# A change to a kernel

A Trainium2 kernel in Tile. Each change is traced through the code before it is run; then its result is given, and at the end why.

## The inputs

From the reference program:

~~~python
kernel_name = 'mk_gnn_resnorm_d2_gnn_256_fa9d8e'
~~~

The reference program's inputs, by name, type and shape:

~~~text
x: float32 [20000, 256]
src: int32 [340000]
dst: int32 [340000]
edge_type_8: int32 [340000]
L0_gnn_W1: float32 [8, 256, 256]
L0_gnn_self_w1: float32 [256, 256]
L0_gnn_b1: float32 [256]
L0_gnn_W2: float32 [8, 256, 256]
L0_gnn_self_w2: float32 [256, 256]
L0_gnn_b2: float32 [256]
L1_gnn_W: float32 [256, 256]
L1_gnn_a_l: float32 [1, 4, 64]
L1_gnn_a_r: float32 [1, 4, 64]
~~~

## The kernel

This version passes the check below. Parts that the changes do not touch are left out, as marked.

~~~python
from contextlib import ExitStack
import concourse.bass as bass
import concourse.tile as tile
from concourse import mybir
from concourse.bass import ds
from concourse.masks import make_identity
from concourse._compat import with_exitstack
F32 = mybir.dt.float32
BF16 = mybir.dt.bfloat16
I32 = mybir.dt.int32
I16 = mybir.dt.int16
FP16 = mybir.dt.float16
# ... lines 13 to 15 left out
DVE = mybir.EngineType.DVE
# ... lines 17 to 19 left out
P = 128
# ... lines 21 to 26 left out
T = 15
LEN = P + 5
DROP = LEN - P
ROWS = 8 * T
SLOTS = T * DROP
CH = T * LEN
T3 = 17
TH = (T + 1) // 2
BN = P // 2
HOME = BN - 3
CARRY = 12
AHEAD = 21
QS = 2
# ... lines 40 to 61 left out
):
    nc = tc.nc
    N, D = x.shape
# ... lines 65 to 70 left out
    last = N - (NB - 1) * P
# ... lines 72 to 74 left out
    TC = NT // P
# ... lines 76 to 80 left out
    NC = -(-COLS // T)
    RAW = min(30, NC // 2)
    CS = QS * LEN
# ... lines 84 to 86 left out
    assert tail > DROP * T and N * 512 < 2 ** 24
    SR = D + H
# ... lines 89 to 97 left out
    mid = T / 2
    lows = [max(0, int(HOME + slope * (t - mid) - 3.5 - 0.5 * vary * abs(t - mid) ** 0.5)) for t in range(T)]
    ends = [min(P, int(HOME + slope * (t + 1 - mid) + 5 + 0.5 * vary * abs(t + 1 - mid) ** 0.5)) for t in range(T)]
    HOME_LAST = int(HOME + slope * (tail / 2 / LEN - mid))
    lows[0], lows[T - 1], ends[T - 1] = 0, max(lows[T - 1], P - 21), P
    windows = list(zip(lows, ends))
    assert all(a <= b for (_, b), (a, _) in zip(windows, windows[1:]))
    halves = [(0, TH), (TH, T)]
# ... lines 106 to 149 left out
    def rows(i):
        return last if i == NB - 1 else P
    def tiles_of(b):
        return min(T3, -(-(last * T3 + BN) // P)) if b == NB - 1 else T3
    def load_weights(pool, w, own, bias):
        wt = pool.tile([P, 2, R + 1, D], F32, name="wt", bufs=1)
        for k in range(2):
            nc.scalar.dma_start(wt[:, k, :R, :], w[:, k * P:(k + 1) * P, :].rearrange("r p o -> p r o"))
            nc.scalar.dma_start(wt[:, k, R, :], own[k * P:(k + 1) * P, :])
# ... lines 159 to 189 left out
        rs = pool.tile([P, 1], F32, name="rs")
# ... lines 191 to 193 left out
    def load_types(pool, w, own):
        wt = pool.tile([P, 2, R + 1, D], F32, name="wt", bufs=1)
        for k in range(2):
            nc.scalar.dma_start(wt[:, k, :R, :], w[:, k * P:(k + 1) * P, :].rearrange("r p o -> p r o"))
            nc.scalar.dma_start(wt[:, k, R, :], own[k * P:(k + 1) * P, :])
# ... lines 199 to 230 left out
    def split_in(sp):
# ... lines 232 to 238 left out
        for i in range(NB + 1):
            if i + 2 < NB:
                vs[i + 2] = load(i + 2)
            if old:
                n, b, left, s = old
                nc.scalar.copy(s[:n, 1], left[:n])
# ... lines 245 to 248 left out
            if old:
                nc.vector.tensor_sub(s[:n, 2], left[:n], s[:n, 1])
                nc.sync.dma_start(xs[b * P:b * P + n], s[:n].rearrange("p k d -> p (k d)"))
                old = None
            if i < NB:
                left = sp.tile([P, D], F32, name="rest")
                nc.vector.tensor_sub(left[:m], v[:m], t[:m, 0])
                old = m, i, left, t
            yield
    def hr_parts(pool, row):
        n = row.shape[0]
        parts = row[:, SR + H:].bitcast(BF16).rearrange("p (k h) -> p k h", k=3)
        left = row[:, D:SR]
        for k in range(3):
            nc.vector.tensor_copy(parts[:, k], left)
            if k < 2:
                rest = pool.tile([n, H], F32, name=f"rest{k}")
                nc.vector.tensor_sub(rest, left, parts[:, k])
                left = rest
# ... lines 268 to 271 left out
        for of in (xs, h2s):
# ... lines 273 to 295 left out
    def load_ends(pool, keep):
        ends_of = [(pool if i else keep).tile([1, NC], I32, name=f"ends{i}") for i in range(3)]
        f = NC - 1
        for i, (c, z) in enumerate(((0, 0), (CH // 2, tail // 2), (CH - 1, tail - 1))):
# ... lines 300 to 303 left out
    def place_frames(ends_of, to):
        first, mid, end = ends_of
        nc.vector.memset(first[:, 0:1], 0)
# ... lines 307 to 311 left out
        nc.vector.tensor_tensor(to, mid, first, op=ALU.min)
# ... lines 313 to 315 left out
        return first
    def edges(k, keep, pools, ps, words):
# ... lines 318 to 327 left out
        def flat(of, q, n, none, e, after=0):
# ... lines 329 to 354 left out
        for name, of in zip(("hi", "lo"), words):
# ... lines 356 to 371 left out
        for t, (a, b) in enumerate(windows):
            nc.gpsimd.memset(edge[:, 0, t::T], float(a))
            nc.gpsimd.memset(edge[:, 1, t::T], float(R * (b - a)))
        pick = pool.tile([1, 15 * T], F32, name="pick")
        nc.gpsimd.memset(pick, 0.0)
        nc.gpsimd.memset(pick[:, 7 * T:8 * T], 1.0)
# ... lines 378 to 381 left out
        own = keep.tile([P, CS], BF16, name="ownloops")
        nc.vector.memset(own, 0.0)
# ... lines 384 to 386 left out
        for a in range(8):
            nc.tensor.matmul(pb[z, :NQ], pick[:, (7 - a) * T:(15 - a) * T], ff[:, a::8], start=(a == 0), stop=False)
# ... lines 389 to 407 left out
        for s, (q, n) in enumerate(slices):
# ... lines 409 to 425 left out
            at = pool.tile([P, QS, LEN], F32, name="at")[z, :n]
            nc.vector.scalar_tensor_tensor(at, fd, float(R), ft, op0=ALU.mult, op1=ALU.add)
            if s and tick():
                yield
            nc.vector.tensor_tensor(at, at, rat0[z, q:q + n].unsqueeze(2).to_broadcast([ROWS, n, LEN]), op=ALU.subtract)
# ... lines 431 to 434 left out
            same = pool.tile([P, QS, LEN], BF16, name="same")[z, :n]
# ... lines 436 to 445 left out
            by = pool.tile([P, QS, LEN], BF16, name="by")[z, :n]
# ... lines 447 to 451 left out
            nc.vector.tensor_scalar(v, at, 1.0, 0.0, op0=ALU.add, op1=ALU.max)
# ... lines 453 to 487 left out
            nc.vector.tensor_single_scalar(v, at, 1.0, op=ALU.add)
# ... lines 489 to 507 left out
            for x in range(2):
                over = pool.tile([P, QS, LEN], BF16, name="over")[z, :n]
                if x:
                    nc.vector.tensor_scalar(over, at, lims[z, 1:2], None, op0=ALU.is_ge)
                else:
                    nc.vector.tensor_single_scalar(over, at, 0.0, op=ALU.is_lt)
# ... lines 514 to 535 left out
            owns = own[z, :f].rearrange("p (q l) -> p q l", l=LEN)
# ... lines 537 to 566 left out
            out_ = pool.tile([P, QS, P], BF16, name="same")[z, :n]
# ... lines 568 to 631 left out
        for of, name in ((odd, "pr"), (own, "pl")):
            pt = ps.tile([P, 512], F32, name=name)
            for c in range(0, CS, 512):
                n = min(512, CS - c)
                nc.tensor.matmul(pt[0:1, :n], ones16, of[:, c:c + n], start=(c == 0), stop=(c + n == CS))
            sums.append(pt[0:1, :min(512, CS)])
        yield
        nc.vector.tensor_tensor(step[:, 1], firsts, k["bases"], op=ALU.subtract)
        nc.vector.tensor_single_scalar(step[:, 1], step[:, 1], float(CARRY - 1), op=ALU.is_gt)
        wide = pool.tile([1, 1], F32, name="wide")
        nc.vector.tensor_reduce(wide, step.rearrange("p a j -> p (a j)"), op=ALU.add, axis=AX.X)
        yield
        short = pool.tile([1, 1], F32, name="short")
        nc.vector.tensor_single_scalar(short, firsts[:, NC - 2:NC - 1], float(N - P), op=ALU.is_gt)
        nc.vector.tensor_add(wide, wide, short)
        wrongs = pool.tile([1, 1], F32, name="wrongs")
        nc.vector.tensor_reduce(wrongs, sums[0], op=ALU.add, axis=AX.X)
        yield
        many = pool.tile([1, 1], F32, name="many")
        nc.vector.tensor_reduce(many, sums[1], op=ALU.add, axis=AX.X)
        nc.vector.tensor_single_scalar(many, many, float(N), op=ALU.not_equal)
        nc.vector.tensor_add(wide, wide, wrongs)
        nc.vector.tensor_add(bad, wide, many)
        yield
    def node_of(bases, j, most=N - 1):
        return nc.values_load(bases[0:1, j:j + 1], engines=[SP], min_val=0, max_val=most,
                              skip_runtime_bounds_check_because=NODE)
    def by_chunks(table, ahead, k, pools, weights, load, use, side, pace, last, ranks, raw=0, parts=None):
        gp, sp, ps, pi, sums = pools
        wt, b3 = weights
        idx, code = k["idx"], k["code"]
        count = [T] * (NC - 1) + [COLS - (NC - 1) * T]
        tiles = [(j, t) for j in range(NC) for t in range(count[j])]
        got, loaded, hot, loop = {}, {}, {}, {}
        def gather(u):
            g, of = gp.tile([P, 3 * D], BF16, name="g"), table
            if tiles[u][0] < raw:
                g, of = g[:, :2 * D].bitcast(F32), x
            elif parts:
                for _ in parts:
                    pass
            got[u] = g
            nc.gpsimd.indirect_dma_start(
                out=g, out_offset=None, in_=of,
                in_offset=bass.IndirectOffsetOnAxis(ap=idx[:, u:u + 1], axis=0))
        def codes(c, n):
            return code[:, c:c + n]
        def compare_raw(j, q):
            h, f = q // 2, q * TH // 2
            m = min(TH // 2, T - f)
            w, c = R * widths[h], j * T + f
            s = sp.tile([P, TH, w], BF16, name=f"s{h}").rearrange("p t w -> p (t w)").bitcast(F32)
            s = hot[j, q] = s.rearrange("p (t w) -> p t w", w=w)
            nc.vector.tensor_tensor(s[:, :m], pi[:, 1:w + 1].unsqueeze(1).to_broadcast([P, m, w]),
                                    codes(c, m).unsqueeze(2).to_broadcast([P, m, w]), op=ALU.is_equal)
        def compare(j, h):
            f, e = halves[h]
            w, c = R * widths[h], j * T + f
            if j >= NC or f >= count[j]:
                return
            m = min(e, count[j]) - f
            s = hot[j, h] = sp.tile([P, TH, w], BF16, name=f"s{h}")
            nc.vector.tensor_tensor(s[:, :m], pi[:, 1:w + 1].unsqueeze(1).to_broadcast([P, m, w]),
                                    codes(c, m).unsqueeze(2).to_broadcast([P, m, w]), op=ALU.is_equal)
        def loop_marks(j):
            if j >= NC:
                return
            a = sp.tile([SLOTS, P], BF16, name="la")
            nc.vector.tensor_tensor(a, pi[:SLOTS, :P], k["node"][:, j:j + 1].to_broadcast([SLOTS, P]), op=ALU.is_equal)
            b = sp.tile([SLOTS, R], BF16, name="lb")
            nc.vector.tensor_tensor(b, pi[:SLOTS, :R], k["type"][:, j:j + 1].to_broadcast([SLOTS, R]), op=ALU.is_equal)
            loop[j] = a, b
        def loop_hots(j):
            if j >= NC:
                return
            a, b = loop.pop(j)
            x = WIDE + 1 + 3 * NK + j % 2 * R
            po = pi[:, x:x + R]
            nc.tensor.matmul(po, a, b, start=True, stop=True, skip_group_check=True)
            s = sp.tile([P, 2 * BN * R], BF16, name="lm", bufs=1)
            s = s.bitcast(F32) if raw and j < raw + 2 else s[:, :BN * R]
# ... lines 713 to 727 stand in the diff
            s = hot[j, t // n][:, t % n, :]
            for q in range(2):
                f, g = max(b, q * BN), min(e, (q + 1) * BN)
                if f < g:
                    yield q, f - q * BN, g - q * BN, s[:, R * (f - b):R * (g - b)]
        first_end = max(t for t in range(T) if windows[t][0] < BN)
        def evacuate(j, a, q, to):
            for h in range(2):
                o = to[:, h, :, q * BN:(q + 1) * BN]
                i = a[h, q].rearrange("p n r -> p r n")
                if h and q:
                    nc.vector.tensor_copy(o, i)
                else:
                    nc.scalar.copy(o, i)
        def make(j, to, rows_):
            pm = ps.tile([P, 512], F32, name="pm")
            for h in range(2):
                if rows_.dtype == F32:
                    nc.tensor.transpose(pm[:, D + h * P:D + (h + 1) * P], rows_[:, h * P:(h + 1) * P], ident)
                    continue
                for x in range(3):
                    nc.tensor.matmul(pm[:, D + h * P:D + (h + 1) * P], rows_[:, x * D + h * P:x * D + (h + 1) * P],
                                     identb, start=(x == 0), stop=(x == 2))
            ot = sp.tile([P, 2, P], F32, name="ot")
            nc.scalar.copy(ot.rearrange("p h n -> p (h n)"), pm[:, D:])
            yield
            yield
            yield
            p = pm[:, :D]
            for h in range(2):
                nc.tensor.matmul(p, ot[:, h, :], wt[:, h, R, :], start=(h == 0), stop=False)
            yield
            nc.tensor.matmul(p, ones3, b3, start=False, stop=False)
            for i in range(2 * R):
                nc.tensor.matmul(p, to[:, i % 2, i // 2, :P], wt[:, i % 2, i // 2, :], start=False,
                                 stop=(i == 2 * R - 1))
                if i % 2 and i < 2 * R - 1:
                    yield
            after = use(j, p, loaded.pop(j)[1])
            using.append([after, next(after)])
        making, using = [], []
        def make_on():
            if making and next(making[0], making) is making:
                making.pop(0)
        def use_on():
            if using and not (using[0][1] and ranks.pending):
                using[0][1] = next(using[0][0], using)
                if using[0][1] is using:
                    using.pop(0)
        for u in range(min(ahead, len(tiles))):
            gather(u)
        for j in range(min(2, NC)):
            loaded[j] = load(j)
        if raw:
            for q in range(4):
                compare_raw(0, q)
        else:
            compare(0, 0)
        while "ready" not in k:
            next(side)
        loop_marks(0)
        loop_hots(0)
# ... lines 790 to 795 stand in the diff
            if t == 0:
                a = {}
                old, to = to, sums[j % 2]
                if j + 2 < NC:
                    loaded[j + 2] = load(j + 2)
                if j >= raw:
                    compare(j, 1)
            if 0 < j < raw and t % (TH // 2) == 0 and t < T - TH // 2:
                compare_raw(j, t // (TH // 2) + 1)
            if t == T - TH // 2 and j + 1 < raw:
                compare_raw(j + 1, 0)
            if t == TH - 2:
                loop_marks(j + 1)
            if t == TH and j + 1 >= raw:
# ... lines 810 to 827 stand in the diff
                    if j and q == 0:
                        at = nc.values_load(k["steps"][0:1, j - 1:j], engines=[DVE], min_val=0, max_val=P - 1,
                                            skip_runtime_bounds_check_because=NODE)
                        first = to[:, :, :, :CARRY].rearrange("p h r n -> p (h r) n")
                        nc.vector.tensor_add(first, first, old[:, :, :, ds(at, CARRY)].rearrange("p h r n -> p (h r) n"))
            make_on()
            if t == n - 1:
                making.append(make(j, to, loaded[j][0]))
# ... lines 836 to 849 stand in the diff
                tc.tile_pool(name="rs", bufs=2) as sp, tc.tile_pool(name="rw", bufs=1) as wp, \
                tc.tile_pool(name="rp", bufs=1, space=PSUM) as ps, tc.manual_schedule():
            k = {}
            ranks = ordered(keep, k)
            parts = split_rows()
            first = heads(k, keep, wp, ps, words, parts)
            next(first)
            pi = cps.tile([P, WIDE + 1 + 3 * NK + 2 * R], F32, name="pi")
            coded = wp.tile([P, H, HF], F32, name="prod").rearrange("p h f -> p (h f)")[:, :3 * NK]
            nc.gpsimd.iota(coded.rearrange("p (k j) -> p k j", j=3), pattern=[[1, NK], [STEP, 3]], base=0,
                           channel_multiplier=0, allow_small_or_imprecise_dtypes=True)
            nc.vector.tensor_copy(pi[:, WIDE + 1:WIDE + 1 + 3 * NK], coded)
            nc.vector.tensor_copy(pi[:, :WIDE], wide_iota)
            nc.vector.memset(pi[:, WIDE:WIDE + 1], 0.0)
            sums = [wp.tile([P, 2, R, P + CARRY], F32, name=f"to{i}") for i in range(2)]
            for to in sums:
                nc.vector.memset(to[:, :, :, P:], 0.0)
            pools = gp, sp, ps, pi, sums
            side = order(ranks, ps, pi, words)
            round_one(k, pools, wp, first, parts, side, ranks)
            round_two(k, pools, wp, side, ranks)
    def heads(k, keep, wp, ps, words, parts):
        biases = [wp.tile([3, D], BF16, name=f"b3{i}") for i in range(2)]
        k["b3"] = biases
        pools = [None]
        rest = edges(k, keep, pools, ps, words)
        with tc.tile_pool(name="edges", bufs=1) as cp:
            pools[0] = cp
            next(rest)
            loaded = [wp.tile([3, D], F32, name=f"bt{i}") for i in range(2)]
            for bt, bias in zip(loaded, (b1, b2)):
                nc.scalar.dma_start(bt, bias.unsqueeze(0).to_broadcast([3, D]))
            while "ready" not in k:
                next(rest)
                yield
            for of, bt in zip(biases, loaded):
                yield from bias_parts(wp, of, bt)
            while next(rest) != "pause":
                yield
        with tc.tile_pool(name="fill", bufs=1) as fp:
            yield from fill_rows(fp)
        for i, _ in enumerate(parts):
            yield
            if i % 2:
                yield
        with tc.tile_pool(name="edges", bufs=1) as cp:
            pools[0] = cp
            yield from rest
        yield from ends_weights(k, wp)
    def order(ranks, ps, pi, words):
        with tc.tile_pool(name="rank", bufs=2) as op:
            yield from ranks.rank(op, ps, pi[:, WIDE:WIDE + 1])
        with tc.tile_pool(name="order", bufs=2) as op:
# ... lines 903 to 908 stand in the diff
    def ends_weights(k, wp):
        wt = k["wgt"] = wp.tile([P, 2, SR + H], F32, name="wgt")
        nc.scalar.dma_start(wt[:, :, :D], wg.rearrange("(k p) o -> p k o", p=P))
        al = wp.tile([P, 2, H, HF], F32, name="al")
        nc.scalar.dma_start(al[:, 0], a_l.to_broadcast([P, H, HF]))
        nc.scalar.dma_start(al[:, 1], a_r.to_broadcast([P, H, HF]))
        yield
        yield
        yield
        for i in range(2):
            for s, c in ((1, D), (0, SR)):
                prod = wp.tile([P, H, HF], F32, name="prod")
                nc.vector.tensor_mul(prod, wt[:, i, :D].rearrange("p (h f) -> p h f", h=H), al[:, s])
                nc.vector.tensor_reduce(wt[:, i, c:c + H], prod, op=ALU.add, axis=AX.X)
                yield
    def load_rows(sp, table, at):
        r = sp.tile([P, 3 * D], BF16, name="own", bufs=4)
        nc.sync.dma_start(r, table[ds(at, P), :])
        return r
    def round_one(k, pools, wp, first, parts, side, ranks):
        _, sp, ps, _, _ = pools
        weights = load_types(wp, w1, self1), k["b3"][0]
        def load(j):
            if j < RAW + 2:
                r = sp.tile([P, 3 * D], BF16, name="own", bufs=4)[:, :2 * D].bitcast(F32)
                nc.sync.dma_start(r, x[ds(node_of(k["bases"], j, N - P), P), :])
                return r, None
            return load_rows(sp, xs, node_of(k["bases"], j)), None
        def steps():
            for _ in first:
                yield
            for _ in side:
                yield
        def use(j, p, _):
            h = sp.tile([P, 3, D], BF16, name="h3")
            nc.scalar.activation(h[:, 0, :], p, AF.Relu)
            left = sp.tile([P, D], F32, name="left")
            nc.vector.scalar_tensor_tensor(left, p, 0.0, h[:, 0, :], op0=ALU.max, op1=ALU.subtract)
            yield
            nc.scalar.copy(h[:, 1, :], left)
            yield
            nc.vector.tensor_sub(h[:, 2, :], left, h[:, 1, :])
            yield
            nc.sync.dma_start(h2s[ds(node_of(k["bases"], j), P), :], h.rearrange("p k d -> p (k d)"))
        by_chunks(xs, AHEAD, k, pools, weights, load, use, steps(),
                  lambda u: not ranks.begun or (u % 5 < 3 if ranks.placed else u % 4), False, ranks, RAW, parts)
    def round_two(k, pools, wp, side, ranks):
        _, sp, ps, _, _ = pools
        weights = load_types(wp, w2, self2), k["b3"][1]
        wt = k["wgt"]
        def load(j):
            at = node_of(k["bases"], j)
            y = sp.tile([P, D], F32, name="y", bufs=4)
            if j < NC - 1:
                nc.sync.dma_start(y, x[ds(node_of(k["bases"], j, N - P), P), :])
            else:
                nc.sync.dma_start(y, xp[ds(at, P), :])
            return load_rows(sp, h2s, at), y
        def use(j, p, y):
            nc.vector.tensor_add(y, y, p)
            st = sp.tile([P, 6], F32, name="st")
            nc.vector.bn_stats(st, y)
            mv = sp.tile([P, 2], F32, name="mv")
            nc.vector.bn_aggr(mv, st)
            yield
            rs = sp.tile([P, 2], F32, name="rs")
            nc.scalar.activation(rs[:, 0:1], mv[:, 1:2], AF.Sqrt, bias=eps)
            yield
            nc.vector.reciprocal(rs[:, 0:1], rs[:, 0:1])
            nc.vector.scalar_tensor_tensor(rs[:, 1:2], mv[:, 0:1], -1.0, rs[:, 0:1], op0=ALU.mult, op1=ALU.mult)
            yield
            x1 = sp.tile([P, D], F32, name="x1")
            nc.scalar.activation(x1, y, AF.Identity, bias=rs[:, 1:2], scale=rs[:, 0:1])
            yield
            yield
            yield
            yield True
            pt = ps.tile([P, 512], F32, name="pr")
            for i in range(2):
                nc.tensor.transpose(pt[:, i * P:(i + 1) * P], x1[:, i * P:(i + 1) * P], ident)
# ... lines 989 to 1000 left out
            at = node_of(k["bases"], j)
            nc.sync.dma_start(x1s[ds(at, P), :], x1)
            nc.sync.dma_start(table3s[ds(at + 1, P), :], row)
        by_chunks(h2s, AHEAD, k, pools, weights, load, use, side, lambda u: u % 5 < 3, True, ranks)
    class ordered:
        def __init__(self, keep, k):
            self.k = k
            self.pending = False
            self.over = self.begun = self.placed = False
# ... lines 1010 to 1015 left out
            self.at = keep.tile([P, -(-NB * (T3 + 1) // P)], I32, name="at")
# ... lines 1017 to 1046 left out
        def rank(self, sp, ps, zero):
            self.begun = True
# ... lines 1049 to 1058 left out
            def marks(b, total=None):
                mask = sp.tile([P, width], BF16, name="mask")
                for h, (c, e) in enumerate(halves):
# ... lines 1062 to 1087 left out
            all_ = sp.tile([P, 1], F32, name="all", bufs=1)
# ... lines 1089 to 1111 left out
            for b in range(NK):
                at, old = start[:, b:b + 1], None
                nxt = marks(b + 1) if b + 1 < NK else None
                coming = None
                for i, (c, n) in enumerate(cuts):
                    scan = ps.tile([P, 512], F32, name=("pl", "pr")[i % 2])[:, :n]
                    nc.vector.tensor_tensor_scan(scan, mask[:, c:c + n], zero.to_broadcast([P, n]), at,
                                                 op0=ALU.add, op1=ALU.add)
                    at = scan[:, n - 1:n]
# ... lines 1121 to 1154 left out
        def places(self, sp, ps):
# ... lines 1156 to 1210 left out
                some = sp.tile([P, T3 + 1], F32, name="some", bufs=1)
                nc.vector.tensor_scalar(some[:n], iota[:n, :T3 + 1], c[:n, G:], None, op0=ALU.is_le)
                of = sp.tile([P, T3 + 1], I32, name="of", bufs=1)
# ... lines 1214 to 1218 left out
            nc.sync.dma_start(self.at[:, :full], cols3[:full * P, :].rearrange("(l p) o -> p (l o)", p=P))
            if m > full * P:
                nc.vector.memset(self.at[:, full:], 0)
                nc.sync.dma_start(self.at[:m - full * P, full:], cols3[full * P:, :])
            yield
        def write(self, sp, ps, pi):
            k = self.k
            lots = self.lots
            held = sp.tile([P, NB], F32, name="held", bufs=1)
# ... lines 1228 to 1230 left out
            def begin(g):
# ... lines 1232 to 1235 left out
                begun = sp.tile([P, 2, NB], F32, name="begun")
                nc.scalar.copy(begun, x)
                mine = sp.tile([P, NB], F32, name="mine")
                nc.vector.tensor_scalar(mine, begun[:, 0, :], self.row, None, op0=ALU.is_le)
                group[g] = begun[:, 1, :], mine
# ... lines 1241 to 1256 left out
            def bring(m):
                g, _, n, first, last = lots[m]
                if first:
# ... lines 1260 to 1263 left out
                for x in range(n):
                    nc.tensor.matmul(pl[0].rearrange("p a b -> p (a b)"), a[:, x, :],
                                     ranked.pop((m, x)).rearrange("p a b -> p (a b)"),
                                     start=(first and x == 0), stop=(last and x == n - 1))
                made.pop(m)
                if last:
# ... lines 1270 to 1314 left out
            for m, (g, _, _, first, _) in enumerate(lots):
                more = m + 1 < len(lots)
                if first:
# ... lines 1318 to 1334 left out
        def unpack(self, sp, ps, to3, own3):
# ... lines 1336 to 1338 left out
            for i in range(len(lots)):
                r = sp.tile([P, P], I32, name="t", bufs=len(lots))
                nc.gpsimd.indirect_dma_start(
                    out=r, out_offset=None, in_=recs3,
                    in_offset=bass.IndirectOffsetOnAxis(ap=self.at[:, i:i + 1], axis=0))
# ... lines 1344 to 1347 left out
            for r, (b, m) in zip(rs, lots):
# ... lines 1349 to 1352 left out
                own = sp.tile([P, P], BF16, name="uo")
                nc.scalar.copy(own[:m], bits[:m])
                nc.sync.dma_start(ownd[b:b + m, :], own[:m])
# ... lines 1356 to 1365 left out
    def split(pool, v, shape, name):
        parts = pool.tile([P, *shape[:-1], 3, shape[-1]], BF16, name=name)
        left = v
        at = (slice(None),) * len(shape)
        for k in range(3):
            nc.vector.tensor_copy(parts[(*at, k)], left)
            if k < 2:
                rest = pool.tile([P, *shape], F32, name=f"{name}{k}")
                nc.vector.tensor_sub(rest, left, parts[(*at, k)])
                left = rest
        return parts
    def attention(words):
        with tc.tile_pool(name="ac", bufs=1) as cp, tc.tile_pool(name="ag", bufs=4) as gp, \
# ... lines 1379 to 1393 left out
            LN = 4
# ... lines 1395 to 1398 left out
            def load_ob(b, q):
# ... lines 1400 to 1406 left out
                at = b * (T3 + 1) + 4 * q
                nc.sync.dma_start(obs[b][:, 4 * q:4 * q + n].rearrange("p t q -> p (t q)"),
                                  ownd[at:at + n, :].rearrange("t q -> (t q)").unsqueeze(0).to_broadcast([P, n * P]))
# ... lines 1410 to 1526 left out
            def measure(k):
# ... lines 1528 to 1530 left out
                at = k["b"] % LN
                if at == 0:
                    norms.append((sp.tile([P, LN, 2], F32, name="mv"), []))
                nc.vector.bn_aggr(norms[-1][0][:, at, :], st)
                norms[-1][1].append((k["b"], o))
            def write(k):
# ... lines 1537 to 1540 left out
                rs = sp.tile([P, LN, 2], F32, name="rs")
# ... lines 1542 to 1544 left out
                for i, (b, o) in enumerate(done):
# ... lines 1546 to 1549 left out
            def step(i):
                a, b, c = (blocks.get(x) for x in (i, i - 1, i - 2))
# ... lines 1552 to 1642 left out
    def general_path(keep):
        def sort(k, pool, psum, key, other, typ):
# ... lines 1645 to 1667 left out
            before = psum.tile([EP, NB], F32, name="before")
# ... lines 1669 to 1674 left out
            first = pool.tile([P, NB], F32, name="first")
            nc.vector.tensor_tensor_scan(first, ntf, zeros[:, :NB], 0.0, op0=ALU.add, op1=ALU.add)
            nc.vector.tensor_sub(first, first, ntf)
            base = pool.tile([EP, NB], F32, name="base")
            nc.vector.scalar_tensor_tensor(base, first[:EP], float(P), before, op0=ALU.mult, op1=ALU.add)
# ... lines 1680 to 1683 left out
            begun = pool.tile([P, TC], F32, name="begun")
            le = pool.tile([P, NB], F32, name="le")
            for j in range(TC):
                nc.vector.tensor_scalar(le, first, tid[:, j:j + 1], None, op0=ALU.is_le, op1=ALU.add,
                                        accum_out=begun[:, j:j + 1])
            bid = pool.tile([P, TC], I32, name="bid")
            nc.vector.tensor_scalar(bid, begun, -1.0, None, op0=ALU.add)
# ... lines 1691 to 1698 left out
            slot = pool.tile([EP, F], I32, name="slot", bufs=2)
# ... lines 1700 to 1704 left out
        def scatter(k, slot, recs):
            group = f"rec{k}"
            for j in range(slot.shape[1]):
# ... lines 1708 to 1710 left out
                tc.declare_no_dep(st.ins, group=group, reason="each edge has a slot of its own")
# ... lines 1712 to 1756 left out
        def relational(k, table, agg):
            U = 4
            with tc.tile_pool(name="loop", bufs=2) as lp, tc.tile_pool(name="loop_ps", bufs=4, space=PSUM) as lps, \
# ... lines 1760 to 1780 left out
                    slot = tp.tile([EP, n], I32, name="slot")
# ... lines 1782 to 1825 left out
        with tc.tile_pool(name="acc", bufs=1) as ap:
# ... lines 1827 to 1831 left out
            with tc.tile_pool(name="loop", bufs=2) as lp, tc.tile_pool(name="loop_ps", bufs=2, space=PSUM) as lps, \
                    tc.tile_pool(name="loop_io", bufs=1) as io:
                def compute(loc, blocks, g):
                    s = one_hot(lp, loc, U)
                    pst = lps.tile([P, U, P], F32, name="pst")
                    for u in range(U):
                        nc.tensor.transpose(pst[:, u, :], s[:, u, :], ident)
                    st = lp.tile([P, U, P], F32, name="st")
                    nc.scalar.copy(st, pst)
                    pen = lp.tile([P, U, P], F32, name="pen")
                    nc.scalar.activation(pen, pst, AF.Copy, bias=-BIG, scale=BIG)
                    top = lp.tile([P, U, H], F32, name="top")
                    for u in range(U):
                        pr = lps.tile([P, H, P], F32, name="pr")
                        for h in range(H):
                            nc.tensor.transpose(pr[:, h, :], g[:, u, GW + h:GW + h + 1].to_broadcast([P, P]), ident)
                        own = lp.tile([P, H, P], F32, name="own")
                        nc.vector.tensor_add(own, pr, pen[:, u, :].unsqueeze(1).to_broadcast([P, H, P]))
                        nc.vector.tensor_reduce(top[:, u, :], own, op=ALU.max, axis=AX.X)
                    now = lp.tile([P, U, 2 * H], F32, name="now")
                    down = lp.tile([P, U, H], F32, name="down")
                    pe = lps.tile([P, U, 2 * H], F32, name="pe")
                    at = [hs[:, ds(b, 1), :].rearrange("p o d -> p (o d)") for b in blocks]
                    a = lp.tile([P, U, H], F32, name="a")
                    for u in range(U):
                        nc.vector.tensor_copy(a[:, u, :], at[u][:, :H])
                    nc.vector.tensor_add(a, a, top)
                    nc.vector.scalar_tensor_tensor(lift[:, :, H:], a, SLOPE, a, op0=ALU.mult, op1=ALU.max)
                    for u in range(U):
                        nc.vector.tensor_max(now[:, u, :], at[u], lift[:, u, :])
                        nc.vector.tensor_sub(down[:, u, :], at[u][:, H:], now[:, u, H:])
                        nc.vector.tensor_copy(at[u][:, H:], now[:, u, H:])
                        nc.tensor.matmul(pe[:, u, :], st[:, u, :], now[:, u, :], start=True, stop=True)
                    nc.scalar.activation(down, down, AF.Exp)
                    e = lp.tile([P, U, H], F32, name="e")
                    nc.vector.tensor_add(e, pe[:, :, :H], g[:, :, GW:])
                    nc.vector.scalar_tensor_tensor(e, e, SLOPE, e, op0=ALU.mult, op1=ALU.max)
                    nc.vector.tensor_sub(e, e, pe[:, :, H:])
                    nc.scalar.activation(e, e, AF.Exp)
                    m = lp.tile([P, U, H, GH], F32, name="m")
                    nc.vector.tensor_mul(m, g[:, :, :GW].rearrange("p u (h f) -> p u h f", h=H),
                                         e.unsqueeze(3).to_broadcast([P, U, H, GH]))
                    for u in range(U):
                        po = lps.tile([P, H, GH], F32, name="po")
                        nc.tensor.matmul(po, s[:, u, :], m[:, u], start=True, stop=True)
                        to = acc[:, ds(blocks[u], 1), :].rearrange("p o (h f) -> p (o h) f", h=H)
                        nc.vector.tensor_mul(to, to, down[:, u, :].unsqueeze(2).to_broadcast([P, H, GH]))
                        nc.vector.tensor_add(to, to, po)
                edge_loop(1, table3, GR, U, 8, 2, io, compute)
            with tc.tile_pool(name="end", bufs=3) as ep:
                for i in range(NB):
                    n = rows(i)
                    y = ep.tile([P, D], F32, name="y")
                    nc.sync.dma_start(y, x1d[i * P:(i + 1) * P, :])
                    heads = acc[:, i, :].rearrange("p (h f) -> p h f", h=H)
                    den = ep.tile([P, H], F32, name="den")
                    nc.vector.tensor_scalar_max(den, heads[:, :, HF], 1e-30)
                    nc.vector.reciprocal(den, den)
                    o = ep.tile([P, H, HF], F32, name="o")
                    nc.vector.tensor_mul(o, heads[:, :, :HF], den.unsqueeze(2).to_broadcast([P, H, HF]))
                    of = o.rearrange("p h f -> p (h f)")
                    nc.vector.tensor_add(of, of, y)
                    layer_norm(ep, of, y)
                    nc.scalar.dma_start(out[i * P:i * P + n, :], y[:n])
    with tc.tile_pool(name="words", bufs=1) as both:
        words = [both.tile([P, WORDS], I32, name=f"words{i}") for i in range(2)]
        rounds(words)
        attention(words)
    with tc.If(flag_of(bad, "flag2") != 0):
        first_products()
        with tc.tile_pool(name="keep", bufs=1) as keep:
            general_path(keep)
_INS = ["x", "src", "dst", "edge_type_8", "L0_gnn_W1", "L0_gnn_self_w1", "L0_gnn_b1", "L0_gnn_W2",
        "L0_gnn_self_w2", "L0_gnn_b2", "L1_gnn_W", "L1_gnn_a_l", "L1_gnn_a_r"]
def kernel(**inputs):
    import numpy as np
    import concourse.bacc as bacc
    from concourse.bass_utils import run_bass_kernel_spmd
    nc = bacc.Bacc("TRN2", target_bir_lowering=False, num_devices=1)
    arrays, args = {}, []
    for name in _INS:
        a = np.ascontiguousarray(inputs[name])
        arrays[f"in_{name}"] = a
        args.append(nc.dram_tensor(f"in_{name}", a.shape, mybir.dt.from_np(a.dtype), kind="ExternalInput").ap())
    out = nc.dram_tensor("out_0", arrays["in_x"].shape, F32, kind="ExternalOutput").ap()
# ... lines 1917 to 1919 stand in the diff
~~~

## The check

Each version is built for the chip and then run in the instruction-level simulator with its race detector on. The run must end, and the outputs must be finite and agree with the reference within bounds. A version can fail by a data race, a semaphore race, a deadlock, NaN or inf, wrong values, a read of memory that it has not written, or a refusal by the build. The simulator fills memory that was never written with NaN and refuses most reads of bytes that still belong to an earlier tile. Tile gives a tile its slot at its first write; tiles of one tag take their slots in the order in which the code first writes them, while other ready work may be reordered; a deadlock over slots is found when the kernel is built. The race detector takes semaphore waits and drains, with what follows from them, as order. Queue order serves between TensorE's matmuls and transposes, except in the row-tile case below; on another engine it does not order a compute instruction's write after an earlier compute instruction's read, whatever the distance. It also counts as data races, when nothing orders them, two engines on one PSUM bank and 32-partition quadrant, reads included; two matmuls from different row tiles of one tiling mode into one bank and quadrant; and two Pool instructions in which different Q7 cores both read or both write the same 16 partitions, the cores being counted from each operand's start partition. A wait on an engine's compute instruction covers its earlier compute instructions. Most reads of SBUF or PSUM bytes last written under another tensor's name are refused, padding included.

## Change 1, to the kernel above

~~~diff
--- before.py
+++ after.py
@@ -713,15 +713,16 @@
             loop[j] = s
             nc.vector.tensor_tensor(s.rearrange("p (n r) -> p n r", r=R), k["half"].unsqueeze(2).to_broadcast([P, BN, R]),
                                     po.unsqueeze(1).to_broadcast([P, BN, R]), op=ALU.mult)
-        def loop_sums(j, q):
+        def loop_sums(j, h, q):
             own, s = loaded[j][0], loop[j]
             x = slice(q * BN, (q + 1) * BN)
             n_parts = 1 if own.dtype == F32 else 3
-            for h in range(2):
+            begun = (h, q) in a
+            if not begun:
                 a[h, q] = ps.tile([P, BN, R], F32, name=f"a{h}{q}")
-                for v in range(n_parts):
-                    nc.tensor.matmul(a[h, q].rearrange("p n r -> p (n r)"), own[x, v * D + h * P:v * D + (h + 1) * P],
-                                     s[x], start=(v == 0), stop=(v == n_parts - 1), skip_group_check=True)
+            for v in range(n_parts):
+                nc.tensor.matmul(a[h, q].rearrange("p n r -> p (n r)"), own[x, v * D + h * P:v * D + (h + 1) * P],
+                                 s[x], start=(v == 0 and not begun), stop=(v == n_parts - 1), skip_group_check=True)
         def spans(j, t):
             b, e = windows[t]
             n = TH // 2 if j < raw else TH
@@ -790,6 +791,7 @@
         to = old = None
         a = {}
         for u, (j, t) in enumerate(tiles):
+            globals()['cur']=(u,last)
             n = count[j]
             if u + ahead < len(tiles):
                 gather(u + ahead)
@@ -810,18 +812,20 @@
                 compare(j + 1, 0)
             if t == TH + 1:
                 loop_hots(j + 1)
-            if t in (0, 3):
-                loop_sums(j, t // 3)
+            for i, at in enumerate((1, 2, T - 3, T - 2) if n == T else range(1, 5)):
+                if t == at:
+                    loop_sums(j, i % 2, i // 2)
             g = got.pop(u)
             n_parts = 1 if j < raw else 3
             for h in range(2):
                 for v in range(n_parts):
                     for q, b, e, s in spans(j, t):
-                        if (h, q) not in a:
+                        first = (h, q) not in a
+                        if first:
                             a[h, q] = ps.tile([P, BN, R], F32, name=f"a{h}{q}")
                         nc.tensor.matmul(a[h, q][:, b:e, :].rearrange("p n r -> p (n r)"),
                                          g[:, v * D + h * P:v * D + (h + 1) * P], s,
-                                         start=False, stop=(v == n_parts - 1), skip_group_check=True)
+                                         start=first, stop=(v == n_parts - 1), skip_group_check=True)
             for q in range(2):
                 if t == (n - 1 if q or n <= first_end else first_end):
                     evacuate(j, a, q, to)
@@ -836,14 +840,18 @@
             if pace(u) and not ranks.over:
                 next(side, None)
             use_on()
+        print("AT END", flush=True)
         while making or using:
             make_on()
             if ranks.over or using and using[0][1] and ranks.pending:
                 next(side, None)
             use_on()
+        left = 0
         for _ in side if last else range(12):
+            left += 1
             if not last:
                 next(side, None)
+        print("LEFT", last, left, flush=True)
     def rounds(words):
         with tc.tile_pool(name="pi", bufs=1, space=PSUM) as cps, tc.tile_pool(name="rows", bufs=1) as keep, \
                 tc.tile_pool(name="rg", bufs=AHEAD + 1) as gp, \
@@ -903,6 +911,7 @@
             yield from ranks.places(op, ps)
             yield from ranks.write(op, ps, pi)
         ranks.over = True
+        print('OVER', globals().get('cur'), flush=True)
         yield
         with tc.tile_pool(name="unpack", bufs=2) as up:
             yield from ranks.unpack(up, ps, *words)
@@ -1917,3 +1926,4 @@
     with tile.TileContext(nc) as tc:
         gnn_kernel(tc, *args, out)
     return run_bass_kernel_spmd(nc, [arrays], core_ids=[0]).results[0]["out_0"]
+import concourse.bacc as bacc
~~~

### Trace

1. The hunks, in order.
- `loop_sums(j, h, q)`: handles one accumulator `a[h, q]` per call. It allocates only if `(h, q)` is not yet in `a`; `start=(v == 0 and not begun)`. It touches PSUM tags `a00`, `a01`, `a10`, `a11` (pool `rp`, `bufs=1`), `own`, `loop[j]` (tag `lm`, `bufs=1`).
- `globals()['cur']`: Python only.
- Schedule: the calls move from `t in (0, 3)` to t = 1, 2, 12, 13 (full chunk) or 1 to 4 (short chunk), with h = i % 2, q = i // 2.
- Edge matmul: `start=False` becomes `start=first`, set when the matmul allocates the tile.
- Prints, a counter `left`, a trailing import: Python only.

2. Constants. T = 15, BN = 64, TH = 8, so `T - 3` = 12, `T - 2` = 13, `TH + 1` = 9. R's definition is left out; the input name `edge_type_8` suggests 8. Then `a[h, q]` is 64 × 8 × 4 = 2048 bytes, one bank. No tag is added, so space is unchanged. The local `first` is rebound to an AP in the carry code and reassigned before each later test, which is harmless.

3. What does `loop[j]` hold at t = 12 and 13? In `by_chunks`, `if t == TH + 1: loop_hots(j + 1)` runs at t = 9. It executes `s = sp.tile([P, 2 * BN * R], BF16, name="lm", bufs=1)`, stores it as `loop[j + 1]` and writes it on VectorE with `tensor_tensor(... op=ALU.mult)`.
- Old order for chunk 0: `loop_hots(0)` writes lm#0; reads at t = 0 and t = 3; lm#1 is written at t = 9. All readers of lm#0 come before the first write of lm#1.
- New order for chunk 0 (n = 15): lm#0 read at t = 1 and 2 (q = 0); lm#1 written at t = 9; lm#0 read again at t = 12 (`loop_sums(0, 0, 1)`) and t = 13 (`loop_sums(0, 1, 1)`).
- The tag has one slot. lm#1 gets it at its first write, and only after lm#0 is released, which needs the TensorE matmuls of t = 12 and 13. So the VectorE write issued at t = 9 depends on matmuls the code issues later.

4. Is that a cycle? `rounds` opens `tc.manual_schedule()`. By its name each engine keeps program order. The Trainium skill, "PSUM — Partial Sum Buffer", states that the VectorE queue is strict FIFO and that matmuls start and complete in program order. With the lm#1 write at its place in the VectorE queue, every later VectorE instruction stands behind it. The question is whether a matmul ahead of the t = 12 or t = 13 loop matmuls needs such an instruction.

5. Chunk 0, round one, where j < raw. `spans` uses `hot[j, t // 4]`. `compare_raw(0, 0..3)` are all issued before the loop, into tags `s0` (q = 0, 1) and `s1` (q = 2, 3), two slots each. So the edge matmuls at t = 9 to 12 need no VectorE work after t = 9. At t = 11, `compare_raw(1, 0)` is needed only by chunk 1. `evacuate(0, a, 0, to)` is all ScalarE for q = 0, since `h and q` is false. No `make` runs during chunk 0. Side steps do run: `pace(u)` is true while `not ranks.begun`, so each tile advances `heads`/`edges`, which mixes VectorE work and matmuls in `ps`; most of those lines are left out. For the main path alone, chunk 0 closes without a cycle.

6. Chunk 1, round one. The condition `0 < j < raw and t % 4 == 0 and t < 11` gives `compare_raw(1, 1)` at t = 0, `(1, 2)` at t = 4, `(1, 3)` at t = 8. lm#2 is written at t = 9. `hot[1, 3]`, read at t = 12, was written at t = 8, ahead of lm#2. `make(0)` advances one step per tile from t = 0: transposes and copy at the first step, own-weight matmuls at the fourth, then seven yielding pairs (steps 5 to 11) and the final pair at step 12, t = 11. The pairs read `to`, evacuated during chunk 0, before lm#2. The carry `tensor_add` writes `sums[1]`, read by `make(1)` only in chunk 2. Here too the printed main path gives TensorE no need of VectorE work issued between t = 9 and t = 13.

7. Side steps between t = 9 and t = 13. `bring` runs matmuls on `a[:, x, :]` and `ranked`, `edges` sums `odd` and `own` (VectorE-written) by matmul after the slices, and tags `pl` and `pr` have one slot and are read by VectorE (`tensor_tensor_scan`, `tensor_reduce`). In round two, `use` is started at t = 11: `x1` depends on VectorE `bn_stats` and `reciprocal` issued after t = 9, and its transposes come seven steps later, in the next chunk, after t = 13, so that chain closes. The side generators advance on three or more of every five tiles over dozens of chunks. A matmul issued in t = 9 to 12 that consumes a VectorE result from the same stretch gives the cycle: lm write waits for the t = 13 matmul, which waits in TensorE order behind the side matmul, which waits for VectorE work behind the lm write. The exact pairs are in left-out lines. Independently, a fixed order that places the first write of lm#1 while lm#0 still has unissued readers has no free slot to give, which the build reports as a slot deadlock.

8. The accumulation flags, should the build get through. At t = 0 the first edge matmul has `start=True` on columns `R*b:R*e` of `a[h, 0]`, with `lows[0] = 0`. That page states that `first_mm` clears the bits over the whole bank for the written quadrants, and later matmuls overwrite where the bit is clear. The output spans 128 partitions. Parts v = 1, 2 accumulate; `loop_sums` at t = 1, 2 adds on window 0's columns and overwrites the rest. For q = 1, windows reach node 64 near t = 7; the loop matmul at t = 12 or 13 covers all 512 columns before `evacuate` at t = 14. Every column is written, and the sums are right.

9. Timing of q = 0 and the short chunk. `first_end` lies near the middle, above 2, so q = 0 is evacuated after its loop sums. The last chunk has `tail > 75` edges' worth; its `count` formula uses `COLS`, which is left out, so n ≥ 5 cannot be confirmed. `loop_hots(NC)` returns at once, leaving lm undisturbed there.

10. Row tiles. `own[x]` with q = 0 is partitions 0 to 63, q = 1 is 64 to 127, writing different banks `a·0` and `a·1`. Edge matmuls use all 128 rows, another tiling mode. No same-mode pair from different row tiles shares a bank. `own` (`bufs=4`) is now held to t = 13, but `make(j)` reads it later still, so its lifetime is unchanged.

11. Weighing. Flags, banks and operands close. The open fault is tag `lm` with `bufs=1`: the next tile is first written at t = 9 while the current one is read at t = 12 and 13, in every full chunk from chunk 0. Under a manual schedule with side work interleaved, the build is expected to find a slot deadlock. With the order kept, a pass needs that no matmul up to the loop matmuls of t = 13 needs VectorE work behind the lm write. The forecast is a deadlock found at build.

Verdict before the run: it deadlocks (chance of passing: 17 in 100).

### Result

The version deadlocked.

~~~text
DeadlockException: Deadlock detected!
Tile lm_622 (needed by I-623, InstTensorTensor from kernel.py::714) is waiting for a slot of tag 'lm' (without tag= or offset=, a tile's tag is its name) of pool 'rs' (bufs=1); all of that tag's slots are held by lm_489.
Tile g_663 (needed by I-666, InstDMACopy from kernel.py::674) is waiting for a slot of tag 'g' (without tag= or offset=, a tile's tag is its name) of pool 'rg' (bufs=22); all of that tag's slots are held by g_376, g_380, g_384, g_388, g_392, g_396, g_400, g_404, g_408, g_491, g_511, g_521, g_535, g_544, g_556, g_569, g_582, g_599, g_617, g_629, g_640, g_654.
If the tiles on a line above must be live at the same time, raise bufs= for their tag or give some of them another tag.
  line 1926, in kernel: with tile.TileContext(nc) as tc:
~~~

## Trying a fix

Step 3 found it: lm_622, written by I-623 at `if t == TH + 1`, waits for lm_489, still needed at t = 12 and 13; `bufs=1`. The 22 held g slots are likely a consequence. Writing after t = 13 needs no extra space.

~~~diff
--- before.py
+++ after.py
@@ -811,5 +811,5 @@
             if t == TH and j + 1 >= raw:
                 compare(j + 1, 0)
-            if t == TH + 1:
+            if t == T - 1:
                 loop_hots(j + 1)
             for i, at in enumerate((1, 2, T - 3, T - 2) if n == T else range(1, 5)):
~~~

At t = 14 every reader of the old `lm` tile has been issued, so the write waits only for earlier work. Each chunk with a successor has 15 tiles, and the next reader comes at t = 1. No bytes or banks are added. The risks left are a last chunk shorter than five tiles, whose count rests on the left-out `COLS`, and side steps in left-out lines meeting the moved matmul in `pi`. A pass is likely. Chance of passing: 80 in 100.

The patched version passed the check.

The run confirms that the `lm` deadlock is gone and that the check found no second fault. It was not run on a chip. The patch cures the fault and keeps the new schedule and flags. It gives up preparing the next loop tile at t = 9, beside the later edge matmuls. The forecast's risks about `COLS` and the side steps were guesses at left-out lines; neither stopped this run.

## Why change 1 failed

The rule comes from the message: tiles of one tag that are live together need as many slots. Before the change, `if t in (0, 3)` ended all reads of `lm` before the write at t = 9.

Counting one gather per tile from `g_491` at t = 0, the failed write belongs to chunk 0, and the gather that waits is that of t = 13. The held tiles are u = 12 to 33, so TensorE released u = 11 and stopped before finishing t = 12. The blocker is likely a side-step matmul that needs VectorE work behind I-623; the message does not name it.

On a chip. The build stops while the instructions are being ordered, so no program exists and nothing reaches a chip.

The trace in hindsight. The forecast of a deadlock was right, and step 3 decided it. Step 8 is false in one detail: the `loop_sums` call at t = 2 follows the edge matmuls of t = 1, so it adds on the columns of windows 0 and 1, not of window 0 alone; its conclusion about the sums is unaffected. Step 4 guessed the meaning of `tc.manual_schedule()`. Step 7 rested on left-out side lines for the closing edge. Its sentence that begins "Independently, a fixed order" claims too much: a write that waits for reads issued later on another engine closes a cycle only if one of those reads, or something ahead of it, waits behind that write. The result points to chunk 0 of round one, with TensorE going past t = 9 to t = 11, which fits the side-matmul cycle. The patched version keeps `start=first`, the calls at t = 1 and 2 and `range(1, 5)`, so the conclusions of steps 8 and 9 hold in the simulator.

To carry over. When a change moves a tile's reads later in a hand-ordered loop, compare its new last read with the first write of the next tile of the same tag. With `bufs=1`, place that write after the last read in the code, or give the tag another slot where space allows; placed earlier in the one slot, it waits for reads issued later and can close a cycle.
